# A change to a kernel

A Trainium2 kernel in Tile for eight cores. Each change is traced through the code before it is run; then its result is given, and at the end why.

## The inputs

From the reference program:

~~~python
kernel_name = 'mk_xattn_ffn_d1_seqx_r4_f50d2b'
~~~

The reference program's inputs, by name, type and shape, before any split over the cores:

~~~text
x: bfloat16 [8, 256, 512]
ctx_2048: bfloat16 [8, 256, 512]
mask_Bx1x2048_fk1: bfloat16 [8, 1, 512]
L0_xattn_Wq: bfloat16 [256, 256]
L0_xattn_bq: bfloat16 [256]
L0_xattn_Wk: bfloat16 [256, 256]
L0_xattn_bk: bfloat16 [256]
L0_xattn_Wv: bfloat16 [256, 256]
L0_xattn_bv: bfloat16 [256]
L0_ffn_gate_w: bfloat16 [8, 512]
L0_ffn_w1: bfloat16 [8, 704, 512]
L0_ffn_w2: bfloat16 [8, 512, 352]
~~~

## The kernel

This version passes the check below.

~~~python
from collections import deque
import numpy as np
import ml_dtypes
from concourse import bass, mybir
F32 = mybir.dt.float32
F32R = mybir.dt.float32r
BF = mybir.dt.bfloat16
I32 = mybir.dt.int32
AF = mybir.ActivationFunctionType
ALU = mybir.AluOpType
AX = mybir.AxisListType
NE = 8
CAP = 56
IOFF = (0, 128, 224)
def input_shard_spec():
    ax = ("core_a", "core_b", "hbm")
    return {"x": (ax, None, None), "ctx_2048": (ax, None, None), "mask_Bx1x2048_fk1": (ax, None, None)}
def kernel(tc, ins, outs):
    nc = tc.nc
    V, A, G, T = nc.vector, nc.scalar, nc.gpsimd, nc.tensor
    x, ctx, mask = ins["x"], ins["ctx_2048"], ins["mask_Bx1x2048_fk1"]
    Wq, Wk, Wv = ins["L0_xattn_Wq"], ins["L0_xattn_Wk"], ins["L0_xattn_Wv"]
    bq, bk, bv = ins["L0_xattn_bq"], ins["L0_xattn_bk"], ins["L0_xattn_bv"]
    gw, w1, w2 = ins["L0_ffn_gate_w"], ins["L0_ffn_w1"], ins["L0_ffn_w2"]
    out = outs[0]
    cst = np.zeros((128, 128 + 128 + CAP), np.float32)
    cst[:, 0:128] = np.eye(128)
    cst[:, 128:256] = np.triu(np.ones((128, 128)), 1)
    cst[:, 256:] = np.arange(1, CAP + 1)[None, :]
    cst_d = nc.inline_tensor(cst.astype(ml_dtypes.bfloat16), name="c_bf")
    cf = np.zeros((128, 140), np.float32)
    cf[:, 0:128] = np.eye(128)
    cf[:, 132:140] = np.arange(128)[:, None] // 16 == np.arange(8)[None, :]
    cf[:, 128:132] = (np.arange(128)[:, None] // 16) % 4 == np.arange(4)[None, :]
    cf_d = nc.inline_tensor(cf, name="c_f32")
    with (
        tc.sbuf_pool(name="const", bufs=1) as cp,
        tc.sbuf_pool(name="work", bufs=2) as wp,
        tc.sbuf_pool(name="ffn", bufs=3) as fp,
        tc.psum_pool(name="ps_av", bufs=1) as ps_av,
        tc.psum_pool(name="ps_m", bufs=1) as ps_m,
        tc.psum_pool(name="ps_gu", bufs=2) as ps_gu,
        tc.manual_schedule(engines={mybir.EngineType.PE, mybir.EngineType.Activation, mybir.EngineType.DVE, mybir.EngineType.Pool}),
    ):
        ep_open = tc.sbuf_pool(name="exp", bufs=14)
        ep = ep_open.__enter__()
        sc_open = tc.psum_pool(name="ps_sc", bufs=2)
        ps_sc = sc_open.__enter__()
        ps_l = None
        def ct(shape, dt, name):
            return cp.tile(shape, dt, name=name)
        cs = ct([128, 2, 512], BF, "cs")
        xs = ct([128, 2, 512], BF, "xs")
        nc.sync.dma_start(out=xs[:, 0, :], in_=x[0, 0:128, :])
        nc.scalar.dma_start(out=xs[:, 1, :], in_=x[0, 128:256, :])
        nc.scalar.dma_start(out=cs[:], in_=ctx[0].rearrange("(k p) t -> p k t", p=128))
        wT = {}
        for nm, w in (("k", Wk), ("q", Wq), ("v", Wv)):
            wT[nm] = ct([128, 2, 256], BF, "wT" + nm)
            nc.sync.dma_start_transpose(out=wT[nm][:], in_=w[:, :])
        junk = ct([128, 256], BF, "junk")
        V.memset(junk[:], 0.0)
        gws = ct([8, 512], BF, "gws")
        bb = ct([128, 2, 2], BF, "bb")
        mT = ct([128, 4], BF, "mT")
        cfs = ct([128, 140], F32, "cfs")
        with nc.allow_non_contiguous_dma("tiny"):
            nc.gpsimd.dma_start(out=bb[:, 1, :], in_=bk.rearrange("(k p) -> p k", p=128))
            nc.gpsimd.dma_start(out=bb[:, 0, :], in_=bq.rearrange("(k p) -> p k", p=128))
        nc.gpsimd.dma_start(out=cfs[:], in_=cf_d[:, :])
        with nc.allow_non_contiguous_dma("tiny"):
            nc.gpsimd.dma_start(out=mT[:], in_=mask[0].rearrange("o (k p) -> p (o k)", p=128))
        nc.scalar.dma_start(out=gws[:], in_=gw[:, :])
        ident32, hm, hm8 = cfs[:, 0:128], cfs[:, 128:132], cfs[:, 132:140]
        bvB = ct([128, 256], BF, "bvB")
        nc.gpsimd.dma_start(out=bvB[:], in_=bv.rearrange("(o c) -> o c", o=1).broadcast_to([128, 256]))
        cb = ct([128, 256 + CAP], BF, "cb")
        nc.gpsimd.dma_start(out=cb[:], in_=cst_d[:, :])
        ident, utri, iota1 = cb[:, 0:128], cb[:, 128:256], cb[:, 256 : 256 + CAP]
        ident32r = ct([128, 128], F32R, "ident32r")
        xT = ct([128, 4, 256], BF, "xT")
        nc.sync.dma_start_transpose(out=xT[:], in_=x[0])
        w1f = w1.rearrange("e o h -> (e o) h")
        w2f = w2.rearrange("e h i -> (e h) i")
        w1A = ct([128, 4, 4, 1408], BF, "w1A")
        w1P = [w1A[:, p] for p in range(4)]
        w2A = ct([128, 4, 3, 1024], BF, "w2A")
        w2P = [w2A[:, p] for p in range(4)]
        for p in range(4):
            nc.sync.dma_start_transpose(out=w1P[p], in_=w1f[1408 * p : 1408 * p + 1408, :])
            nc.sync.dma_start_transpose(out=w2P[p][:, 0:2, :], in_=w2f[1024 * p : 1024 * p + 1024, 0:256])
            nc.sync.dma_start_transpose(out=w2P[p][:, 2:3, :], in_=w2f[1024 * p : 1024 * p + 1024, 224:352])
        wps = ps_av.tile([128, 512], F32, name="wps", tag="av")
        for _ in range(18):
            T.matmul(wps[:, 0:256], lhsT=junk[:, 0:128], rhs=junk[:], start=True, stop=True)
        tw = ct([1, 1], F32, "tw")
        V.memset(tw[:], 1.0)
        tw2 = ct([1, 1], F32, "tw2")
        A.activation(out=tw2[:], in_=tw[:], func=AF.Exp)
        mhalf = ct([128, 2], F32, "mhalf")
        V.memset(mhalf[:], -0.5)
        vaug = ct([128, 4, 16, 32], BF, "vaug")
        V.memset(vaug[:, 0:2], 0.0)
        st = ct([128, 2, 6], F32, "st")
        mv = ct([128, 2, 2], F32, "mv")
        for k in range(2):
            V.bn_stats(out=st[:, k, :], in_=xs[:, k, :])
        for k in range(2):
            V.bn_aggr(out=mv[:, k, :], in_=st[:, k, :])
        rs = ct([128, 2], F32, "rs")
        V.tensor_scalar_add(out=rs[:], in0=mv[:, :, 1], scalar1=1e-5)
        G.tensor_tensor(out=rs[:], in0=rs[:], in1=mhalf[:], op=ALU.pow)
        G.memset(vaug[:, 2:4, :, 17:32], 0.0)
        xn = ct([128, 2, 512], BF, "xn")
        for k in range(2):
            V.tensor_scalar(out=xn[:, k, :], in0=xs[:, k, :], scalar1=mv[:, k, 0:1], scalar2=rs[:, k : k + 1],
                            op0=ALU.subtract, op1=ALU.mult)
        bcol = ct([128, 2, 2], F32, "bcol")
        V.tensor_copy(out=bcol[:], in_=bb[:])
        bm0 = ct([128, 1], F32, "bm0")
        V.tensor_tensor(out=bm0[:], in0=bcol[:, 0, 0:1], in1=hm[:, 0:1], op=ALU.mult)
        def pad_rows(p):
            G.memset(w2P[p][0:32, 2, :], 0.0)
        kT = [ct([128, 512], BF, f"kT{b}") for b in range(2)]
        qf = [None, ct([128, 512], BF, "qf")]
        qz = [[ct([128, 512], BF, f"qz{b}_{j}") for j in range(4)] for b in range(2)]
        qps = []
        def project(b, i):
            nm, src = (("q", xn), ("k", cs))[i]
            ps = ps_gu.tile([128, 512], F32, name="proj", tag="gu")
            for k in range(2):
                T.matmul(ps[:], lhsT=wT[nm][:, k, 128 * b : 128 * b + 128], rhs=src[:, k, :], start=(k == 0), stop=(k == 1))
            bc = bcol[:, i, b : b + 1]
            if i:
                if b == 0:
                    A.activation(out=kT[b][:], in_=ps[:], func=AF.Identity, bias=bc)
                else:
                    V.tensor_scalar_add(out=kT[b][:], in0=ps[:], scalar1=bc)
            elif b == 0:
                A.activation(out=qz[b][0][:, 0:256], in_=ps[:, 0:256], func=AF.Identity, bias=bm0[:], scale=hm[:, 0:1])
                V.tensor_scalar(out=qz[b][0][:, 256:], in0=ps[:, 256:], scalar1=bc, scalar2=hm[:, 0:1], op0=ALU.add, op1=ALU.mult)
                qps.append(ps)
            else:
                V.tensor_scalar_add(out=qf[b][:], in0=ps[:], scalar1=bc)
        def split_heads(b, j):
            if b:
                V.tensor_scalar(out=qz[b][j][:], in0=qf[b][:], scalar1=hm[:, j : j + 1], scalar2=None, op0=ALU.mult)
            else:
                V.tensor_scalar(out=qz[b][j][:], in0=qps[0][:], scalar1=bcol[:, 0, 0:1], scalar2=hm[:, j : j + 1], op0=ALU.add, op1=ALU.mult)
        project(0, 1)
        project(0, 0)
        wps2 = ps_m.tile([128, 512], F32, name="wps2", tag="m")
        for _ in range(10):
            T.matmul(wps2[:, 0:256], lhsT=junk[:, 0:128], rhs=junk[:], start=True, stop=True)
        split_heads(0, 1)
        mTf = ct([128, 4], F32, "mTf")
        V.tensor_copy(out=mTf[:], in_=mT[:])
        V.tensor_copy(out=ident32r[:], in_=ident32)
        bvm = ct([128, 4, 256], BF, "bvm")
        def make_v(s):
            ps = (ps_m, ps_gu)[s % 2].tile([128, 512], F32, name="vps", tag=("m", "gu")[s % 2])
            V.tensor_scalar(out=bvm[:, s, :], in0=bvB[:], scalar1=mTf[:, s : s + 1], scalar2=None, op0=ALU.mult)
            G.tensor_copy(out=vaug[:, s, :, 16:17], in_=mT[:, s : s + 1].unsqueeze(1).broadcast_to([128, 16, 1]))
            for k in range(2):
                T.matmul(ps[:, 0:256], lhsT=cs[:, k, 128 * s : 128 * s + 128], rhs=wT["v"][:, k, :], start=(k == 0), stop=(k == 1))
            V.scalar_tensor_tensor(out=vaug[:, s, :, 0:16], in0=ps[:, 0:256].rearrange("p (h d) -> p h d", d=16),
                                   scalar=mTf[:, s : s + 1],
                                   in1=bvm[:, s, :].rearrange("p (h d) -> p h d", d=16), op0=ALU.mult, op1=ALU.add)
        es = {}
        def score(k, pr):
            g, s = divmod(k, 4)
            b, j = g // 2, 2 * (g % 2) + pr
            sc = ps_sc.tile([128, 2, 512], F32, name="sc", tag="sc")
            for i in range(2):
                T.matmul(sc[:, i, :], lhsT=kT[b][64 * i : 64 * i + 64, 128 * s : 128 * s + 128],
                         rhs=qz[b][j][64 * i : 64 * i + 64, :], start=True, stop=True)
            e = ep.tile([128, 2, 512], BF, name="e", tag="e")
            A.activation(out=e[:], in_=sc[:], func=AF.Exp, scale=0.25)
            es[k, pr] = e
        xTr = ct([128, 4, 256], F32R, "xTr")
        at = [ct([128, 4, 128], F32R, f"at{p}") for p in range(2)]
        dens = ct([128, 4, 4, 4], F32, "dens")
        avs = {}
        def attend(k):
            g, s = divmod(k, 4)
            b, u = divmod(g, 2)
            if s == 0:
                avs[g] = ps_av.tile([128, 512], F32, name="av", tag="av")
            av = avs[g]
            for pr in range(2):
                for i in range(2):
                    o = 32 * (2 * i + pr)
                    T.matmul(av[o : o + 32, :], lhsT=vaug[:, s, 8 * b + 2 * u + pr + 4 * i, :], rhs=es[k, pr][:, i, :],
                             start=(s == 0), stop=(s == 3))
            if s == 3:
                ao = wp.tile([128, 512], F32R, name="ao")
                if calm[0]:
                    A.copy(out=ao[:], in_=av[:])
                else:
                    V.tensor_copy(out=ao[:], in_=av[:])
                avs[g] = ao
        def turn(g):
            b, u = divmod(g, 2)
            ao = avs[g]
            tp = ps_av.tile([128, 512], F32, name="tp", tag="av")
            for t in range(4):
                T.transpose(tp[:, 128 * t : 128 * t + 128].bitcast(F32R), ao[:, 128 * t : 128 * t + 128], ident32r[:])
            dn = dens[:, g]
            V.reciprocal(out=dn, in_=tp[:].rearrange("p (t j d) -> p t j d", t=4, j=4)[:, :, :, 16])
            rd = wp.tile([128, 4, 4], F32, name="rd")
            V.scalar_tensor_tensor(out=rd[:], in0=dn, scalar=1e30, in1=mTf[:].unsqueeze(2).broadcast_to([128, 4, 4]), op0=ALU.min, op1=ALU.mult)
            tv = tp[:].rearrange("p (m r d) -> p m r d", m=8, r=2)[:, :, :, 0:16]
            own = at[b][:].rearrange("p t (i c) -> p (t i) c", i=2)[:, :, 32 * u : 32 * u + 32]
            V.tensor_tensor(out=own.rearrange("p m (r d) -> p m r d", r=2), in0=tv,
                            in1=rd[:].rearrange("p t (i r) -> p (t i) r", i=2).unsqueeze(3).broadcast_to([128, 8, 2, 16]), op=ALU.mult)
        gT = ct([128, 4, 8], F32R, "gT")
        gc = ct([8, 512], F32, "gc")
        def make_gate():
            G.tensor_copy(out=xTr[:], in_=xT[:])
            gst = ct([8, 6], F32, "gst")
            gmv = ct([8, 2], F32, "gmv")
            V.bn_stats(out=gst[:], in_=gws[:])
            V.bn_aggr(out=gmv[:], in_=gst[:])
            V.tensor_scalar(out=gc[:], in0=gws[:], scalar1=gmv[:, 0:1], scalar2=None, op0=ALU.subtract)
        def turn_gate():
            gps = ps_m.tile([128, 512], F32, name="gps", tag="m")
            for k in range(4):
                T.transpose(gps[:, 8 * k : 8 * k + 8], gc[:, 128 * k : 128 * k + 128], ident32[0:8, 0:8])
            V.tensor_copy(out=gT[:], in_=gps[:, 0:32].rearrange("p (k e) -> p k e", k=4))
        lgx = ct([128, 2, 8], F32, "lgx")
        def gate_x(p):
            ps = ps_gu.tile([128, 512], F32, name="lgx", tag="gu")
            for k in range(4):
                T.matmul(ps[:, 0:8], lhsT=xTr[:, k, 128 * p : 128 * p + 128], rhs=gT[:, k, :], start=(k == 0), stop=(k == 3))
            V.tensor_copy(out=lgx[:, p, :], in_=ps[:, 0:8])
        ovf = ct([128, 2, 8], BF, "ovf")
        ones = ct([128, 128], BF, "ones")
        G.memset(ones[:], 1.0)
        bad = ct([1, 16], F32, "bad")
        bads = ct([1, 8, 16], F32, "bads")
        alarm = ct([1, 1], I32, "alarm")
        NC = 80
        group = [list(range(8))]
        told = []
        def check():
            good = ct([128, NC], BF, "good")
            hi = ct([128, 64], BF, "hi")
            dn = dens[:].rearrange("p a b c -> p (a b c)")
            G.tensor_scalar(out=hi[:], in0=dn, scalar1=1e18, scalar2=None, op0=ALU.is_le)
            G.tensor_scalar(out=good[:, 0:64], in0=dn, scalar1=1e-18, scalar2=None, op0=ALU.is_ge)
            G.tensor_tensor(out=good[:, 0:64], in0=good[:, 0:64], in1=hi[:], op=ALU.mult)
            G.tensor_scalar(out=good[:, 64:80], in0=ovf[:].rearrange("p a e -> p (a e)"), scalar1=float(CAP), scalar2=None, op0=ALU.is_le)
            told.append(good)
        def tell():
            good = told.pop()
            tot = ps_av.tile([128, 512], F32, name="tot", tag="av")
            T.matmul(tot[:, 0:NC], lhsT=ones[:], rhs=good[:], start=True, stop=True)
            cnt = ct([1, 1], F32, "cnt")
            V.reduce_sum(out=cnt[:], in_=tot[0:1, 0:NC], axis=AX.X)
            V.tensor_scalar(out=bad[:], in0=cnt[:].broadcast_to([1, 16]), scalar1=128.0 * NC - 0.5, scalar2=None, op0=ALU.is_lt)
            told.append(tc.collective(replica_groups=group, shared_outs=[bads[:]], sems=1))
            cc = told[0].__enter__()
            told.append(cc)
            told.append(cc.remote_dma_broadcast_einops(bads[:], bad[:], remote_sem=cc.sems[0], repeat="R p f -> S p R f"))
        def heard():
            block, cc, inc = told
            cc.wait_inc(cc.sems[0], inc, acquire=[bads[:]])
            block.__exit__(None, None, None)
            V.reduce_max(out=alarm[:], in_=bads[:].rearrange("p r f -> p (r f)"), axis=AX.X)
        def alarm_flag():
            return nc.values_load(alarm[0:1, 0:1], min_val=0, max_val=1)
        every = [[ct([128, 8, 256], BF, f"every{p}{h}") for h in range(2)] for p in range(2)]
        def ship(p, h, zz):
            e = every[p][h]
            with tc.collective(replica_groups=group, shared_outs=[e[:]], sems=1) as cc:
                inc = cc.remote_dma_broadcast_einops(e[:], zz, remote_sem=cc.sems[0], repeat="R p f -> S p R f")
                cc.wait_inc(cc.sems[0], inc, acquire=[e[:]])
            nc.sync.dma_start(out=out[:, 128 * p : 128 * p + 128, 256 * h : 256 * h + 256].rearrange("r p f -> p r f"), in_=e[:])
        def redo(flag):
            ep_open.__exit__(None, None, None)
            rp_open = tc.sbuf_pool(name="redo", bufs=1)
            rp = rp_open.__enter__()
            def rt(shape, dt, name):
                return rp.tile(shape, dt, name=name)
            with tc.If(flag > 0):
                mk = rt([128, 512], F32, "mk")
                off = rt([128, 512], F32, "off")
                mps = ps_l.tile([128, 512], F32, name="mps", tag="l")
                for c in range(4):
                    T.matmul(mps[:, 128 * c : 128 * c + 128], lhsT=mT[:, c : c + 1].broadcast_to([128, 128]), rhs=ident, start=True, stop=True)
                V.tensor_copy(out=mk[:], in_=mps[:])
                V.tensor_scalar(out=off[:], in0=mk[:], scalar1=-1.0, scalar2=1e6, op0=ALU.add, op1=ALU.mult)
                atf = rt([128, 2, 4, 128], F32R, "atf")
                qs = rt([128, 2, 512], BF, "qs")
                ks = rt([128, 2, 512], BF, "ks")
                for b in range(2):
                    V.tensor_copy(out=ks[:, b, :], in_=kT[b][:])
                    V.tensor_copy(out=qs[:, b, :], in_=qz[b][0][:])
                    for j in range(1, 4):
                        V.tensor_tensor(out=qs[:, b, :], in0=qs[:, b, :], in1=qz[b][j][:], op=ALU.add)
                with tc.For_i(0, 2) as b:
                    with tc.For_i(0, 8) as h:
                        qh = rp.tile([128, 512], BF, name="qh")
                        V.tensor_scalar(out=qh[:], in0=qs[:, bass.ds(b, 1), :].rearrange("p o t -> p (o t)"),
                                        scalar1=hm8[:, bass.ds(h, 1)], scalar2=None, op0=ALU.mult)
                        for t in range(4):
                            ss = ps_l.tile([128, 512], F32, name="ss", tag="l")
                            T.matmul(ss[:], lhsT=qh[:, 128 * t : 128 * t + 128], rhs=ks[:, bass.ds(b, 1), :].rearrange("p o t -> p (o t)"),
                                     start=True, stop=True)
                            d = rp.tile([128, 512], F32, name="d")
                            V.scalar_tensor_tensor(out=d[:], in0=ss[:], scalar=0.25, in1=mk[:], op0=ALU.mult, op1=ALU.mult)
                            V.tensor_tensor(out=d[:], in0=d[:], in1=off[:], op=ALU.add)
                            top = rp.tile([128, 1], F32, name="top")
                            V.reduce_max(out=top[:], in_=d[:], axis=AX.X)
                            V.tensor_scalar(out=top[:], in0=top[:], scalar1=-1.0, scalar2=None, op0=ALU.mult)
                            ex = rp.tile([128, 512], BF, name="ex")
                            A.activation(out=ex[:], in_=d[:], func=AF.Exp, bias=top[:])
                            ept = ps_l.tile([128, 512], F32, name="ept", tag="l")[:, :].bitcast(BF)
                            for c in range(4):
                                T.transpose(ept[:, 128 * c : 128 * c + 128], ex[:, 128 * c : 128 * c + 128], ident)
                            exT = rp.tile([128, 4, 128], BF, name="exT")
                            V.tensor_copy(out=exT[:], in_=ept[:, 0:512].rearrange("p (c t) -> p c t", c=4))
                            avf = ps_l.tile([128, 512], F32, name="avf", tag="l")
                            for c in range(4):
                                T.matmul(avf[:, 0:32], lhsT=exT[:, c, :], rhs=vaug[:, c, bass.ds(8 * b + h, 1), :].rearrange("p o d -> p (o d)"),
                                         start=(c == 0), stop=(c == 3))
                            rf = rp.tile([128, 1], F32, name="rf")
                            V.tensor_scalar_max(out=rf[:], in0=avf[:, 16:17], scalar1=1e-30)
                            V.reciprocal(out=rf[:], in_=rf[:])
                            V.tensor_scalar(out=atf[:, bass.ds(b, 1), t, bass.ds(16 * h, 16)].rearrange("p o d -> p (o d)"), in0=avf[:, 0:16],
                                            scalar1=rf[:], scalar2=mTf[:, t : t + 1], op0=ALU.mult, op1=ALU.mult)
                zf = rt([128, 2, 512], F32, "zf")
                cwf = rt([128, 2, 8], F32, "cwf")
                xbT = rt([128, 2, 4, 128], BF, "xbT")
                for p in range(2):
                    lf = ps_l.tile([128, 512], F32, name="lf", tag="l")
                    yf = ps_l.tile([128, 512], F32, name="yf", tag="l")
                    for k in range(4):
                        T.matmul(lf[:, 0:8], lhsT=xTr[:, k, 128 * p : 128 * p + 128], rhs=gT[:, k, :], start=(k == 0), stop=False)
                    for k in range(4):
                        T.matmul(lf[:, 0:8], lhsT=atf[:, p, k, :], rhs=gT[:, k, :], start=False, stop=(k == 3))
                    for k in range(4):
                        T.transpose(yf[:, 128 * k : 128 * k + 128].bitcast(F32R), atf[:, p, k, :], ident32r[:])
                    lgf = rp.tile([128, 8], F32, name="lgf")
                    V.tensor_copy(out=lgf[:], in_=lf[:, 0:8])
                    mf = rp.tile([128, 8], F32, name="mf")
                    V.max(out=mf[:], in_=lgf[:])
                    sf = rp.tile([128, 8], F32, name="sf")
                    V.tensor_scalar(out=sf[:], in0=lgf[:], scalar1=mf[:, 1:2], scalar2=None, op0=ALU.is_ge)
                    V.tensor_tensor(out=zf[:, p, :], in0=yf[:], in1=xs[:, p, :], op=ALU.add)
                    bsf = rp.tile([128, 6], F32, name="bsf")
                    bmf = rp.tile([128, 2], F32, name="bmf")
                    V.bn_stats(out=bsf[:], in_=zf[:, p, :])
                    V.bn_aggr(out=bmf[:], in_=bsf[:])
                    r = rp.tile([128, 1], F32, name="rsf")
                    V.tensor_scalar_add(out=r[:], in0=bmf[:, 1:2], scalar1=1e-5)
                    G.tensor_tensor(out=r[:], in0=r[:], in1=mhalf[:, 0:1], op=ALU.pow)
                    nf = rp.tile([128, 1], F32, name="nf")
                    V.tensor_scalar(out=nf[:], in0=mf[:, 0:1], scalar1=r[:], scalar2=-1.0, op0=ALU.mult, op1=ALU.mult)
                    cf_ = cwf[:, p, :]
                    A.activation(out=cf_, in_=lgf[:], func=AF.Exp, bias=nf[:], scale=r[:])
                    V.tensor_tensor(out=cf_, in0=cf_, in1=sf[:], op=ALU.mult)
                    uf = rp.tile([128, 1], F32, name="uf")
                    V.reduce_sum(out=uf[:], in_=cf_, axis=AX.X)
                    V.reciprocal(out=uf[:], in_=uf[:])
                    V.tensor_scalar(out=cf_, in0=cf_, scalar1=uf[:], scalar2=0.5, op0=ALU.mult, op1=ALU.mult)
                    xf = rp.tile([128, 512], BF, name="xf")
                    V.tensor_scalar(out=xf[:], in0=zf[:, p, :], scalar1=bmf[:, 0:1], scalar2=r[:], op0=ALU.subtract, op1=ALU.mult)
                    xp = ps_l.tile([128, 512], F32, name="xp", tag="l")[:, :].bitcast(BF)
                    for k in range(4):
                        T.transpose(xp[:, 128 * k : 128 * k + 128], xf[:, 128 * k : 128 * k + 128], ident)
                    V.tensor_copy(out=xbT[:, p], in_=xp[:, 0:512].rearrange("p (k t) -> p k t", k=4))
                with tc.For_i(0, 4) as q:
                    with tc.For_i(0, 2) as p:
                        with tc.For_i(0, 2) as ee:
                            gf = [ps_l.tile([128, 512], F32, name=f"gf{h}", tag="l") for h in range(2)]
                            for h in range(2):
                                for k in range(4):
                                    T.matmul(gf[h][:, 0:352], lhsT=xbT[:, bass.ds(p, 1), k, :].rearrange("p o t -> p (o t)"),
                                             rhs=w1A[:, bass.ds(q, 1), k, bass.ds(704 * ee + 352 * h, 352)].rearrange("p o t -> p (o t)"), start=(k == 0), stop=(k == 3))
                            tf = rp.tile([128, 352], F32, name="tf")
                            A.activation(out=tf[:], in_=gf[0][:, 0:352], func=AF.Tanh, scale=0.5)
                            V.scalar_tensor_tensor(out=tf[:], in0=tf[:], scalar=1.0, in1=gf[0][:, 0:352], op0=ALU.add, op1=ALU.mult)
                            af = rp.tile([128, 352], BF, name="af")
                            V.tensor_tensor(out=af[:], in0=tf[:], in1=gf[1][:, 0:352], op=ALU.mult)
                            ap = ps_l.tile([128, 512], F32, name="ap", tag="l")[:, :].bitcast(BF)
                            for i in range(3):
                                T.transpose(ap[:, 128 * i : 128 * i + 128], af[:, IOFF[i] : IOFF[i] + 128], ident)
                            aT = rp.tile([128, 3, 128], BF, name="aT")
                            V.tensor_copy(out=aT[:], in_=ap[:, 0:384].rearrange("p (i t) -> p i t", i=3))
                            yq = ps_l.tile([128, 512], F32, name="yq", tag="l")
                            for i in range(3):
                                T.matmul(yq[:], lhsT=aT[:, i, :], rhs=w2A[:, bass.ds(q, 1), i, bass.ds(512 * ee, 512)].rearrange("p o t -> p (o t)"), start=(i == 0), stop=(i == 2))
                            zs = zf[:, bass.ds(p, 1), :].rearrange("p o t -> p (o t)")
                            V.scalar_tensor_tensor(out=zs, in0=yq[:], scalar=cwf[:, bass.ds(p, 1), bass.ds(ee + 2 * q, 1)].rearrange("p o t -> p (o t)"),
                                                   in1=zs, op0=ALU.mult, op1=ALU.add)
                zb = rt([128, 2, 512], BF, "zb")
                V.tensor_copy(out=zb[:], in_=zf[:])
                for p in range(2):
                    for h in range(2):
                        ship(p, h, zb[:, p, 256 * h : 256 * h + 256])
            rp_open.__exit__(None, None, None)
        later = []
        flag = []
        calm = [False]
        def settle():
            todo = later[:]
            later.clear()
            for f in todo:
                f()
        def ffn(p):
            late = p == 1
            cyc = [0]
            def bank(name):
                if not late:
                    return ps_m.tile([128, 512], F32, name=name, tag="m")[:, :]
                if name not in ("yp", "op", "tps"):
                    return ps_l.tile([128, 512], F32, name=name, tag="l")[:, :]
                cyc[0] += 1
                if cyc[0] % 2:
                    return ps_av.tile([128, 512], F32, name=name, tag="av")[:, :]
                return ps_m.tile([128, 512], F32, name=name, tag="m")[:, :]
            def gu_bank():
                if late:
                    return ps_l.tile([128, 2, 256], F32, name="gu2", tag="l")[:, :, :]
                cyc[0] += 1
                if calm[0] and cyc[0] % 2 == 0:
                    return ps_l.tile([128, 2, 256], F32, name="gu2", tag="l")[:, :, :]
                return ps_gu.tile([128, 2, 256], F32, name="gu", tag="gu")[:, :, :]
            small = bank if late else (lambda name: ps_gu.tile([128, 512], F32, name=name, tag="gu")[:, :])
            yps = bank("yps")
            T.matmul(yps, lhsT=ident, rhs=xs[:, p, :], start=True, stop=False)
            yield 0.26, 1.0 if late else 0.9
            lg = wp.tile([128, 8], F32, name="lg")
            mx = wp.tile([128, 8], F32, name="mx")
            sel = wp.tile([128, 8], BF, name="sel")
            bst = wp.tile([128, 6], F32, name="bst")
            bmv = wp.tile([128, 2], F32, name="bmv")
            r = wp.tile([128, 1], F32, name="r")
            def logits():
                lps = small("lps")
                for k in range(4):
                    T.matmul(lps[:, 0:8], lhsT=at[p][:, k, :], rhs=gT[:, k, :], start=(k == 0), stop=(k == 3))
                return lps
            def pick(lps):
                V.tensor_tensor(out=lg[:], in0=lps[:, 0:8], in1=lgx[:, p, :], op=ALU.add)
                V.max(out=mx[:], in_=lg[:])
                V.tensor_scalar(out=sel[:], in0=lg[:], scalar1=mx[:, 1:2], scalar2=None, op0=ALU.is_ge)
            def rows():
                for k in range(4):
                    T.matmul(yps[:, 128 * k : 128 * k + 128], lhsT=at[p][:, k, :], rhs=ident32r[:], start=False, stop=(k == 3))
            def norm():
                V.bn_stats(out=bst[:], in_=yps)
                V.bn_aggr(out=bmv[:], in_=bst[:])
                V.tensor_scalar_add(out=r[:], in0=bmv[:, 1:2], scalar1=1e-5)
                G.tensor_tensor(out=r[:], in0=r[:], in1=mhalf[:, 0:1], op=ALU.pow)
            if late:
                rows()
                lps = logits()
                norm()
                pick(lps)
            else:
                lps = logits()
                rows()
                pick(lps)
                norm()
            y1 = wp.tile([128, 512], F32, name="y1")
            xb = wp.tile([128, 512], BF, name="xb")
            if late:
                A.copy(out=y1[:], in_=yps)
            yield 0.7, 0.9
            cps = small("cum")
            T.matmul(cps[:, 0:8], lhsT=utri, rhs=sel[:], start=True, stop=True)
            posm = ovf[:, p, :]
            V.scalar_tensor_tensor(out=posm, in0=cps[:, 0:8], scalar=1.0, in1=sel[:], op0=ALU.add, op1=ALU.mult)
            P = wp.tile([128, 8, CAP], BF, name="P")
            def place(a, b):
                V.tensor_tensor(out=P[:, a:b, :], in0=iota1.unsqueeze(1).broadcast_to([128, b - a, CAP]),
                                in1=posm[:, a:b].unsqueeze(2).broadcast_to([128, b - a, CAP]), op=ALU.is_equal)
            place(0, 4 if late else 2)
            V.tensor_scalar(out=xb[:], in0=y1[:] if late else yps, scalar1=bmv[:, 0:1], scalar2=r[:], op0=ALU.subtract, op1=ALU.mult)
            if not late:
                place(2, 4)
            nm = wp.tile([128, 1], F32, name="nm")
            def rest():
                place(4, 8)
                V.tensor_scalar(out=nm[:], in0=mx[:, 0:1], scalar1=r[:], scalar2=-1.0, op0=ALU.mult, op1=ALU.mult)
                if not late:
                    V.tensor_copy(out=y1[:], in_=yps)
            yield 0.1, 1.7 if not late else 1.2
            xds = {}
            def dispatch(q):
                dps = bank("dps") if late or q > 1 else small("dps")
                for k in range(4):
                    T.matmul(dps[:, 2 * CAP * k : 2 * CAP * (k + 1)], lhsT=xb[:, 128 * k : 128 * k + 128],
                             rhs=P[:, 2 * q : 2 * q + 2, :].rearrange("p e c -> p (e c)"), start=True, stop=True)
                xd = fp.tile([128, 4, 2 * CAP], BF, name=f"xd{p}", bufs=4)
                src = dps[:, 0 : 8 * CAP].rearrange("p (k c) -> p k c", k=4)
                if calm[0]:
                    A.activation(out=xd[:], in_=src, func=AF.Copy)
                else:
                    V.tensor_copy(out=xd[:], in_=src)
                xds[q] = xd
            acs = {}
            def up(e):
                w, xd, c0 = w1P[e // 2], xds[e // 2], CAP * (e % 2)
                apart = late and e == 7
                gu = gu_bank()
                gs = [gu[:, 0, :], gu_bank()[:, 1, :] if apart else gu[:, 1, :]]
                th = fp.tile([128, 3 * CAP], F32, name=f"th{p}")
                a1 = fp.tile([128, 3 * CAP], F32, name=f"a1{p}")
                def gate():
                    A.activation(out=th[:], in_=gs[0][:, 0 : 3 * CAP], func=AF.Tanh, scale=0.5)
                    V.scalar_tensor_tensor(out=a1[:], in0=th[:], scalar=1.0, in1=gs[0][:, 0 : 3 * CAP], op0=ALU.add, op1=ALU.mult)
                def evac():
                    if not apart:
                        gate()
                    ac = fp.tile([128, 3 * CAP], BF, name=f"ac{p}", bufs=8 if late else 5)
                    V.tensor_tensor(out=ac[:], in0=a1[:], in1=gs[1][:, 0 : 3 * CAP], op=ALU.mult)
                    acs[e] = ac
                for half in range(2):
                    for i in range(3):
                        o = 704 * (e % 2) + 352 * half + IOFF[i]
                        for k in range(4):
                            T.matmul(gs[half][:, CAP * i : CAP * i + CAP], lhsT=w[:, k, o : o + 128], rhs=xd[:, k, c0 : c0 + CAP],
                                     start=(k == 0), stop=(k == 3))
                        if i == 2 and half:
                            later.append(evac)
                        elif i == 2 and apart:
                            later.append(gate)
                        yield 0.13, 0.0
            ysb = wp.tile([128, 4, 512], BF, name="ysb")
            def down(q, h0=0, h1=2, name="yp"):
                a, b = 256 * h0, 256 * h1
                yp = bank(name)
                for i in range(3):
                    for ee in range(2):
                        m = 64 if i < 2 else CAP
                        T.matmul(yp[64 * ee : 64 * ee + m, a:b], lhsT=acs[2 * q + ee][:, CAP * i : CAP * i + m],
                                 rhs=w2P[q][:, i, 512 * ee + a : 512 * ee + b], start=(i == 0), stop=(i == 2))
                if calm[0]:
                    A.activation(out=ysb[:, q, a:b], in_=yp[:, a:b], func=AF.Copy)
                else:
                    V.tensor_copy(out=ysb[:, q, a:b], in_=yp[:, a:b])
            def weights():
                pe = wp.tile([128, 8], F32, name="pe")
                A.activation(out=pe[:], in_=lg[:], func=AF.Exp, bias=nm[:], scale=r[:])
                V.tensor_tensor(out=pe[:], in0=pe[:], in1=sel[:], op=ALU.mult)
                sm = wp.tile([128, 1], F32, name="sm")
                V.reduce_sum(out=sm[:], in_=pe[:], axis=AX.X)
                V.reciprocal(out=sm[:], in_=sm[:])
                cw = wp.tile([128, 8], BF, name="cw")
                V.tensor_scalar(out=cw[:], in0=pe[:], scalar1=sm[:], scalar2=0.5, op0=ALU.mult, op1=ALU.mult)
                G.memset(Pw[:, :, CAP:64], 0.0)
                G.tensor_tensor(out=Pw[:, :, 0:CAP], in0=P[:], in1=cw[:].unsqueeze(2).broadcast_to([128, 8, CAP]), op=ALU.mult)
            Pw = wp.tile([128, 8, 64], BF, name="Pw")
            Pc = wp.tile([128, 4, 128], BF, name="Pc")
            dispatch(0)
            yield 0.27, 0.0
            dispatch(1)
            rest()
            yield 0.27, 0.7
            for q in range(4):
                if not late:
                    pad_rows(q)
                yield from up(2 * q)
                if q >= 2:
                    settle()
                    down(q - 2, 0, 1 if late else 2)
                    yield 0.45 if late else 0.9, 0.0
                yield from up(2 * q + 1)
                if q + 2 < 4:
                    dispatch(q + 2)
                    yield 0.27, 0.0
                if q == 0:
                    later.append(weights)
                if q == 2:
                    tpb = (bank if late else small)("tps").bitcast(BF)
                    for qq in range(4):
                        T.transpose(tpb[:, 128 * qq : 128 * qq + 128], Pw[:, 2 * qq : 2 * qq + 2, :].rearrange("p e c -> p (e c)"), ident)
                    (A.copy if calm[0] else V.tensor_copy)(out=Pc[:], in_=tpb[:, 0:512].rearrange("p (q c) -> p q c", q=4))
                    yield 0.3, 0.0
            settle()
            down(2, 0, 1 if late else 2)
            yield 0.45 if late else 0.9, 0.4
            z = wp.tile([128, 512], BF, name="z")
            ev = every[p]
            def combine(op, a, b, qs):
                for q in qs:
                    T.matmul(op[:, 0 : b - a], lhsT=Pc[:, q, :], rhs=ysb[:, q, a:b], start=(q == 0), stop=(q == 3))
            def finish(op, a, b):
                V.tensor_tensor(out=z[:, a:b], in0=op[:, 0 : b - a], in1=y1[:, a:b], op=ALU.add)
            def send(cc, h):
                return cc.remote_dma_broadcast_einops(ev[h][:], z[:, 256 * h : 256 * h + 256], remote_sem=cc.sems[h], repeat="R p f -> S p R f")
            def store(cc, h, inc):
                cc.wait_inc(cc.sems[h], inc, acquire=[ev[h][:]])
                nc.sync.dma_start(out=out[:, 128 * p : 128 * p + 128, 256 * h : 256 * h + 256].rearrange("r p f -> p r f"), in_=ev[h][:])
            settle()
            if not late:
                down(3)
                yield 0.9, 0.8
                op = bank("op")
                combine(op, 0, 512, range(4))
                finish(op, 0, 512)
                heard()
                with tc.collective(replica_groups=group, shared_outs=[e[:] for e in ev], sems=2) as cc:
                    incs = [send(cc, h) for h in range(2)]
                    for h in range(2):
                        store(cc, h, incs[h])
            else:
                with tc.collective(replica_groups=group, shared_outs=[e[:] for e in ev], sems=2) as cc:
                    down(0, 1, 2, "low")
                    down(3, 0, 1)
                    op = [bank("low op")]
                    combine(op[0], 0, 256, range(4))
                    finish(op[0], 0, 256)
                    incs = [send(cc, 0)]
                    down(1, 1, 2, "low")
                    down(2, 1, 2)
                    down(3, 1, 2)
                    op.append(bank("low op"))
                    combine(op[1], 256, 512, range(4))
                    finish(op[1], 256, 512)
                    incs.append(send(cc, 1))
                    flag.append(alarm_flag())
                    for h in range(2):
                        store(cc, h, incs[h])
        urgent = deque()
        fillers = deque()
        for s in range(4):
            fillers.append((s, 0.45, lambda s=s: make_v(s)))
        fillers.append((5, 0.5, lambda: project(1, 1)))
        fillers.append((6, 0.5, lambda: project(1, 0)))
        fillers.append((8, 0.0, make_gate))
        fillers.append((11, 0.3, turn_gate))
        fillers.append((13, 0.5, lambda: gate_x(0)))
        fillers.append((14, 0.5, lambda: gate_x(1)))
        splits = {5: (0, 2), 6: (0, 3), 9: (1, 0), 10: (1, 1), 11: (1, 2), 12: (1, 3)}
        for k in range(0, 16, 2):
            n = 2 * k + 5
            if k < 14:
                urgent.append((n, 0.7, lambda k=k: (attend(k), attend(k + 1))))
            else:
                urgent.append((31, 0.4, lambda: attend(14)))
                urgent.append((33, 0.4, lambda: attend(15)))
            if k % 4 == 2:
                urgent.append((n + (1 if k == 6 else 2), 0.3, lambda k=k: turn(k // 4)))
        genA = ffn(0)
        alive = True
        ready, chain = 19, 3
        def step(gen):
            nonlocal alive
            try:
                return next(gen)
            except StopIteration:
                alive = False
                return 0.0, 0.0
        for n in range(32):
            settle()
            score(n // 2, n % 2)
            if n in splits:
                split_heads(*splits[n])
            budget = 0.45 if n < 24 else 0.62
            if chain and alive and n >= ready:
                c, l = step(genA)
                budget -= c
                ready = n + max(1, int(l / 0.9 + 0.99))
                chain -= 1
            while urgent and urgent[0][0] <= n:
                _, c, f = urgent.popleft()
                f()
                budget -= c
            while fillers and fillers[0][0] <= n and budget > 0.1:
                _, c, f = fillers.popleft()
                f()
                budget -= c
            while alive and budget > 0.06 and n >= ready:
                c, l = step(genA)
                budget -= c
                if l:
                    ready = n + max(1, int(l / 0.9 + 0.99))
        calm[0] = True
        sc_open.__exit__(None, None, None)
        l_open = tc.psum_pool(name="ps_l", bufs=4)
        ps_l = l_open.__enter__()
        clock, ready_a = 0.0, 0.0
        gen_b, ready_b, chain_b = ffn(1), 0.0, True
        waits = 0
        checked = None
        while alive or gen_b is not None or urgent:
            if not urgent and not (chain_b and gen_b is not None and ready_b <= clock):
                settle()
            if checked is not None and clock > checked + 1.5:
                tell()
                checked = None
            if urgent and waits <= 0:
                _, c, f = urgent.popleft()
                f()
                settle()
                clock += c
                waits, ready_b = (1.0, clock) if not urgent else (0.9, 0.0)
                waits_end = clock + waits
                continue
            if urgent and clock >= waits_end:
                waits = 0
                continue
            b_ok = not urgent and gen_b is not None and ready_b <= clock
            a_ok = alive and ready_a <= clock
            if b_ok and (chain_b or not a_ok):
                try:
                    c, l = next(gen_b)
                    clock += c
                    ready_b = clock + l
                    if l == 0.7:
                        chain_b = False
                        check()
                        checked = clock
                except StopIteration:
                    gen_b = None
            elif a_ok:
                c, l = step(genA)
                clock += c
                ready_a = clock + l
            else:
                clock += 0.1
        redo(flag[0])
        l_open.__exit__(None, None, None)
~~~

## The check

Each version is built for the chip and then run in the instruction-level simulator with its race detector on. The run must end, and the outputs must be finite and agree with the reference within bounds. A version can fail by a data race, a semaphore race, a deadlock, NaN or inf, wrong values, a read of memory that it has not written, or a refusal by the build. The simulator fills memory that was never written with NaN and refuses most reads of bytes that still belong to an earlier tile. Tile gives a tile its slot at its first write; tiles of one tag take their slots in the order in which the code first writes them, while other ready work may be reordered; a deadlock over slots is found when the kernel is built.

## Change 1, to the kernel above

~~~diff
--- before.py
+++ after.py
@@ -111,14 +111,14 @@
         V.tensor_scalar_add(out=rs[:], in0=mv[:, :, 1], scalar1=1e-5)
         G.tensor_tensor(out=rs[:], in0=rs[:], in1=mhalf[:], op=ALU.pow)
         G.memset(vaug[:, 2:4, :, 17:32], 0.0)
+        bcol = ct([128, 2, 2], F32, "bcol")
+        V.tensor_copy(out=bcol[:], in_=bb[:])
+        bm0 = ct([128, 1], F32, "bm0")
+        V.tensor_tensor(out=bm0[:], in0=bcol[:, 0, 0:1], in1=hm[:, 0:1], op=ALU.mult)
         xn = ct([128, 2, 512], BF, "xn")
         for k in range(2):
             V.tensor_scalar(out=xn[:, k, :], in0=xs[:, k, :], scalar1=mv[:, k, 0:1], scalar2=rs[:, k : k + 1],
                             op0=ALU.subtract, op1=ALU.mult)
-        bcol = ct([128, 2, 2], F32, "bcol")
-        V.tensor_copy(out=bcol[:], in_=bb[:])
-        bm0 = ct([128, 1], F32, "bm0")
-        V.tensor_tensor(out=bm0[:], in0=bcol[:, 0, 0:1], in1=hm[:, 0:1], op=ALU.mult)
         def pad_rows(p):
             G.memset(w2P[p][0:32, 2, :], 0.0)
         kT = [ct([128, 512], BF, f"kT{b}") for b in range(2)]
@@ -127,29 +127,35 @@
         qps = []
         def project(b, i):
             nm, src = (("q", xn), ("k", cs))[i]
+            bc = bcol[:, i, b : b + 1]
+            if b == 0 and i == 0:
+                for h, pool in enumerate((ps_gu, ps_m)):
+                    ps = pool.tile([128, 512], F32, name="proj", tag=("gu", "m")[h])
+                    for k in range(2):
+                        T.matmul(ps[:, 0:256], lhsT=wT[nm][:, k, 0:128], rhs=src[:, k, 256 * h : 256 * h + 256], start=(k == 0), stop=(k == 1))
+                    qps.append(ps)
+                A.activation(out=qz[b][0][:, 0:256], in_=qps[0][:, 0:256], func=AF.Identity, bias=bm0[:], scale=hm[:, 0:1])
+                V.tensor_scalar(out=qz[b][0][:, 256:], in0=qps[1][:, 0:256], scalar1=bc, scalar2=hm[:, 0:1], op0=ALU.add, op1=ALU.mult)
+                return
             ps = ps_gu.tile([128, 512], F32, name="proj", tag="gu")
             for k in range(2):
                 T.matmul(ps[:], lhsT=wT[nm][:, k, 128 * b : 128 * b + 128], rhs=src[:, k, :], start=(k == 0), stop=(k == 1))
-            bc = bcol[:, i, b : b + 1]
-            if i:
-                if b == 0:
-                    A.activation(out=kT[b][:], in_=ps[:], func=AF.Identity, bias=bc)
-                else:
-                    V.tensor_scalar_add(out=kT[b][:], in0=ps[:], scalar1=bc)
+            if i == 0:
+                V.tensor_scalar_add(out=qf[b][:], in0=ps[:], scalar1=bc)
             elif b == 0:
-                A.activation(out=qz[b][0][:, 0:256], in_=ps[:, 0:256], func=AF.Identity, bias=bm0[:], scale=hm[:, 0:1])
-                V.tensor_scalar(out=qz[b][0][:, 256:], in0=ps[:, 256:], scalar1=bc, scalar2=hm[:, 0:1], op0=ALU.add, op1=ALU.mult)
-                qps.append(ps)
+                A.activation(out=kT[b][:], in_=ps[:], func=AF.Identity, bias=bc)
             else:
-                V.tensor_scalar_add(out=qf[b][:], in0=ps[:], scalar1=bc)
+                V.tensor_scalar_add(out=kT[b][:], in0=ps[:], scalar1=bc)
         def split_heads(b, j):
             if b:
                 V.tensor_scalar(out=qz[b][j][:], in0=qf[b][:], scalar1=hm[:, j : j + 1], scalar2=None, op0=ALU.mult)
             else:
-                V.tensor_scalar(out=qz[b][j][:], in0=qps[0][:], scalar1=bcol[:, 0, 0:1], scalar2=hm[:, j : j + 1], op0=ALU.add, op1=ALU.mult)
+                for h in range(2):
+                    V.tensor_scalar(out=qz[b][j][:, 256 * h : 256 * h + 256], in0=qps[h][:, 0:256], scalar1=bcol[:, 0, 0:1],
+                                    scalar2=hm[:, j : j + 1], op0=ALU.add, op1=ALU.mult)
         project(0, 1)
         project(0, 0)
-        wps2 = ps_m.tile([128, 512], F32, name="wps2", tag="m")
+        wps2 = ps_av.tile([128, 512], F32, name="wps2", tag="av")
         for _ in range(10):
             T.matmul(wps2[:, 0:256], lhsT=junk[:, 0:128], rhs=junk[:], start=True, stop=True)
         split_heads(0, 1)
~~~

### Trace

1. The hunks in order.
- Hunk 1 moves `bcol`, its copy from `bb`, `bm0` and its multiply ahead of `xn`. Shapes and tags are unchanged.
- Hunk 2 has `project(0, 0)` fill two PSUM tiles, one with tag `gu` from `ps_gu` and one with tag `m` from `ps_m`. Each uses columns 0:256, and both go into `qps`. `bc` moves up, and the other branches are reordered.
- Hunk 3 has `split_heads(0, j)` issue two VectorE instructions, reading `qps[0]` and `qps[1]`.
- Hunk 4 moves `wps2` from `ps_m` tag `m` to `ps_av` tag `av`.

2. Hunk 1. Are all inputs of the moved lines written first? `bb` is filled by the two `nc.gpsimd.dma_start` lines above, and `hm` is `cfs[:, 128:132]`, loaded from `cf_d`. Both stand before the move, and outside the moved lines `bcol` and `bm0` are read only in `project` and later. VectorE now waits on those small loads before `xn`. `G.tensor_tensor(out=rs[:] ...)` on Pool needs neither `bcol` nor `xn`, so no cycle forms. The move changes timing only.

3. Hunk 2, values. For `h = 0` the matmuls use `rhs=src[:, k, 0:256]` and for `h = 1` `src[:, k, 256:512]`, with `lhsT=wT["q"][:, k, 0:128]`, the old slice at b = 0. Output `ps[:, 0:256]` is 256 fp32, 1 KiB, inside one 2 KiB bank. The two groups have separate tiles, each opened by `start=(k == 0)`, so neither clears the other's bits. The activation gives `hm * q + bm0`, with `bm0 = bcol * hm`, and the VectorE line gives `(q + bc) * hm`. These match the old results.

4. Hunk 2, the other branches. `i == 0` with b = 1 writes `qf[1]`; `i == 1` with b = 0 writes `kT[0]` on ScalarE; `i == 1` with b = 1 writes `kT[1]` on VectorE. `qf[0]` is `None`, but the early `return` keeps b = 0, i = 0 away from it. The branch mapping is the old one.

5. Hunk 3, values. `qz[0][j][:, 256 * h : 256 * h + 256]` takes `qps[h][:, 0:256]`, so h = 0 and h = 1 cover all 512 columns. Each instruction has one PSUM tensor input and two fp32 [128, 1] scalars in SBUF, which is legal for VectorE.

6. Hunk 4. Tag `av` has `bufs=1`. `wps` is written by 18 matmuls and nobody reads it, so its slot comes free; `wps2` takes it for 10 matmuls, and `attend(0)` later creates `av`. No later reader of `wps2` exists, so tag `av` stays clear.

7. Tag `m` now. `ps_m` is opened with `bufs=1`, so there is one slot. Its first tile is `qps[1]`. How long does it live? Its accessors are the two matmuls, the VectorE write of `qz[0][0][:, 256:]`, and every `split_heads(0, j)`: j = 1 right after `wps2`, j = 2 and j = 3 through `splits = {5: (0, 2), 6: (0, 3), ...}`. The tile's release depends on all its accessors, so the slot comes free only after the VectorE instruction written at n = 6.

8. Which tile follows on tag `m`? `make_v(s)` picks `(ps_m, ps_gu)[s % 2]`, so `make_v(0)` and `make_v(2)` use `m`. Running the main loop:
- n = 0: `score(0, 0)`, n not in `splits`, budget 0.45. `chain` is 3 but `n >= ready` needs 19. `urgent[0][0]` is 5. The filler `(0, 0.45, make_v(0))` satisfies `0 <= 0`, so `make_v(0)` is written; the budget falls to 0.
- n = 1, 2, 3: `make_v(1)`, `make_v(2)`, `make_v(3)`.
- n = 5: `split_heads(0, 2)`.
- n = 6: `split_heads(0, 3)`, the last reader of `qps[1]`.

So `make_v(0)` first writes a new `m` tile at n = 0 while two pairs of reads of the old one are still unwritten.

9. Can the engines get around this? `tc.manual_schedule` names PE, Activation, DVE and Pool, so the instructions on these engines keep the order of the code. On PE, `T.matmul(ps[:, 0:256], lhsT=cs[...], rhs=wT["v"]...)` of `make_v(0)` needs the slot of `qps[1]`. That slot waits for the DVE instructions of `split_heads(0, 3)`. On DVE, `make_v(0)` puts `V.scalar_tensor_tensor(out=vaug[:, 0, ...], in0=ps[:, 0:256] ...)` ahead of `split_heads(0, 2)` and `split_heads(0, 3)`. That instruction reads the output of the blocked matmul. The Trainium skill's TensorE page says MATMULs start and complete in program order, and its PSUM page says the VectorE queue is strict FIFO; neither engine can slip past. The cycle is: matmul of `make_v(0)` → release of `qps[1]` → `split_heads(0, 3)` on DVE → `scalar_tensor_tensor` of `make_v(0)` on DVE → the same matmul.

10. Could the slot be given early, with stale data read instead? The slot is held until the release, and `split_heads(0, 3)` is an accessor of the same tile object in `qps`, so its dependency is known. This is a wait that can never be met, not an overwrite.

11. Was the same thing absent before? The old `m` slot held `wps2`, with no reader, and `make_v(0)` could take it once the 10 junk matmuls had finished. The old `qps[0]` sat in `gu`, where `bufs=2` left the other slot (the k projection's, read once by ScalarE) for `make_v(1)` and `make_v(3)` in turn; `project(1, 1)` does not come before n = 5. In that slot each vps tile is evacuated by its own `scalar_tensor_tensor` before the next one needs it. So the two-slot tag tolerated the long life of `qps[0]`, which the one-slot tag `m` cannot.

12. Tag `gu` in the new version. The k projection takes one slot and `qps[0]` the other until n = 6, as before. At n = 5 `project(1, 1)` can use the free slot. Nothing new arises here.

13. Weighing. The arithmetic, operand rules and bank use of the new code hold. The single fault is the slot cycle on tag `m`: `qps[1]` is kept to n = 6 while `make_v(0)` claims the only slot at n = 0, with DVE order putting the consumer of the blocked matmul first. It depends on no timing, and it needs no data to be met. The forecast is a deadlock over slots, which the build should find.

Verdict before the run: it deadlocks (chance of passing: 3 in 100).

### Result

The version deadlocked.

~~~text
concourse.bass_interp.DeadlockException: Deadlock detected!
Tile vps_269 (needed by I-272, InstMatmult from kernel.py::171) is waiting for a slot of tag 'm' of pool 'ps_m' (bufs=1); all of that tag's slots are held by proj_225.
If the tiles on a line above must be live at the same time, raise bufs= for their tag or give some of them another tag.
Core 0, ins I-273, InstMatmult from kernel.py::171 deadlocked waiting for instruction I-272, InstMatmult from kernel.py::171 to start in instruction I-273
Core 0, ins I-274, InstTensorScalarPtr from kernel.py::172 deadlocked waiting for instruction I-273, InstMatmult from kernel.py::171 to complete in instruction I-274
Core 0, ins I-276, InstMatmult from kernel.py::181 deadlocked waiting for instruction I-273, InstMatmult from kernel.py::171 to start in instruction I-276
Core 0, ins I-277, InstMatmult from kernel.py::181 deadlocked waiting for instruction I-276, InstMatmult from kernel.py::181 to start in instruction I-277
Core 0, ins I-279, InstActivation from kernel.py::184 deadlocked waiting for instruction I-276, InstMatmult from kernel.py::181 to complete in instruction I-279
Core 0, ins I-279, InstActivation from kernel.py::184 deadlocked waiting for instruction I-277, InstMatmult from kernel.py::181 to complete in instruction I-279
Core 0, ins I-281, InstTensorScalarPtr from kernel.py::168 deadlocked waiting for instruction I-274, InstTensorScalarPtr from kernel.py::172 to start in instruction I-281
Core 0, ins I-283, InstMatmult from kernel.py::171 deadlocked waiting for instruction I-277, InstMatmult from kernel.py::181 to start in instruction I-283
Core 0, ins I-284, InstMatmult from kernel.py::171 deadlocked waiting for instruction I-283, InstMatmult from kernel.py::171 to start in instruction I-284
Core 0, ins I-285, InstTensorScalarPtr from kernel.py::172 deadlocked waiting for instruction I-284, InstMatmult fro
~~~

## Trying a fix

Steps 7 to 9 found this. `proj_225` is `qps[1]`, holding tag `m` (bufs=1); `vps_269` at I-272 is `make_v(0)`; I-274 is its `scalar_tensor_tensor`. All reads of `qps[1]` must precede `make_v(0)` on VectorE.

~~~diff
--- before.py
+++ after.py
@@ -159,5 +159,6 @@
         for _ in range(10):
             T.matmul(wps2[:, 0:256], lhsT=junk[:, 0:128], rhs=junk[:], start=True, stop=True)
-        split_heads(0, 1)
+        for j in range(1, 4):
+            split_heads(0, j)
         mTf = ct([128, 4], F32, "mTf")
         V.tensor_copy(out=mTf[:], in_=mT[:])
@@ -642,5 +643,5 @@
         fillers.append((13, 0.5, lambda: gate_x(0)))
         fillers.append((14, 0.5, lambda: gate_x(1)))
-        splits = {5: (0, 2), 6: (0, 3), 9: (1, 0), 10: (1, 1), 11: (1, 2), 12: (1, 3)}
+        splits = {9: (1, 0), 10: (1, 1), 11: (1, 2), 12: (1, 3)}
         for k in range(0, 16, 2):
             n = 2 * k + 5
~~~

All six later reads of the two `qps` tiles now stand before `make_v(0)`, and none needs a result of it, so tag `m` comes free. The `gu` slot also frees earlier. Each `qz[0][j]` has its own storage and is written once, before its scores, with the same values. No space is added. Tag `av` passes from `wps` to `wps2` to `av` with no late reader. A hidden fault elsewhere is the small remaining risk. Chance of passing: 94 in 100.

The patched version passed the check.

The run confirms that tag `m` comes free; the patched version was not run on a chip. The patch cures the fault and keeps both halves. It gives up the placing of j = 2 and 3 at n = 5 and 6.

"must precede `make_v(0)`" is slightly too strong: the reads of `qps[1]` need only precede the `scalar_tensor_tensor` of `make_v(0)`, which waits for the blocked matmuls. The `tensor_scalar` of `make_v(0)` that fills `bvm` does not wait for them. "written once" holds per column: two instructions fill each `qz[0][j]`.

## Why change 1 failed

The rule is Tile's: a slot comes free only after all accessors of its tile, and `tc.manual_schedule` keeps each named engine in code order. A reader that stands on its engine behind an instruction that waits for the slot, directly or through other instructions, is never reached. The link to `split_heads(0, 3)` follows from the code order and the holder that the message names.

Before the change, `wps2` held the slot without readers, and the long-lived `qps[0]` sat in two-slot `gu`.

On a chip. The build stops while the instructions are being ordered, so no program exists and nothing reaches a chip.

The trace in hindsight. Steps 7 to 9 decided it, and the runs bear them out.

Step 8 says "two pairs of reads of the old one are still unwritten". Each `split_heads(0, j)` reads `qps[1]` once, so two reads are open at n = 0, those of j = 2 and j = 3. The patched version writes both before the loop.

Step 12 says "At n = 5 `project(1, 1)` can use the free slot". At n = 5 the urgent `attend(0)`, `attend(1)` cost 0.7 of a budget of 0.45, so no filler runs. `project(1, 1)` comes at n = 6, and `project(1, 0)` at n = 7.

Neither slip touches the finding. Step 10's doubt about an early slot closes with the message's "waiting for a slot".

To carry over. When a tile is moved to a tag with one slot under a manual schedule, list its readers. If another tile of that tag is first written before one of them in code order, check that nothing ahead of that reader on its engine, and nothing that the reader needs, waits for that first write, directly or through other instructions.
